# A change to a kernel

A Trainium2 kernel in Tile. Each change is traced through the code before it is run; then its result is given, and at the end why.

## The inputs

From the reference program:

~~~python
kernel_name = 'mk_conv_seq_d1_conv_nchw384_a830e4'
def setup_inputs(seed: int = 0):
    np.random.seed(seed)
    _w = jnp.asarray
    def _rec_inputs():
        import jax
        import jax.numpy as jnp
        _gk = jax.random.key(seed)
        x = -0.0005058 + 1 * jax.random.normal(jax.random.fold_in(_gk, 1), (4, 384, 48, 48), jnp.float32)
        return x
    x = _rec_inputs()
    def _L0_conv_setup():
        import jax, jax.numpy as jnp
        import numpy as np
        from jax import lax
        DIM = 384
        NUM_HEADS = 8
        HEAD_DIM = DIM // NUM_HEADS
        KS = 7
        LN_EPS = 1e-06
        BN_EPS = 1e-05
        def _layernorm(t, g, b):
            mu = jnp.mean(t, axis=-1, keepdims=True)
            var = jnp.mean(jnp.square(t - mu), axis=-1, keepdims=True)
            return (t - mu) * lax.rsqrt(var + LN_EPS) * g + b
        key = jax.random.key(seed)
        ks = jax.random.split(key, 8)
        B, C, H, W = (4, DIM, 48, 48)
        x = jax.random.normal(ks[0], (B, C, H, W), dtype=jnp.float32)
        conv_w = jax.random.normal(ks[1], (C, 1, KS, KS), dtype=jnp.float32) * (1.0 / KS)
        bn_gamma = jnp.ones((C,), jnp.float32)
        bn_beta = jnp.zeros((C,), jnp.float32)
        bn_mean = jnp.zeros((C,), jnp.float32)
        bn_var = jnp.ones((C,), jnp.float32)
        ln_gamma = jnp.ones((C,), jnp.float32)
        ln_beta = jnp.zeros((C,), jnp.float32)
        qkv_w = jax.random.normal(ks[2], (3 * C, C), dtype=jnp.float32) * C ** (-0.5)
        qkv_b = jnp.zeros((3 * C,), jnp.float32)
        proj_w = jax.random.normal(ks[3], (C, C), dtype=jnp.float32) * C ** (-0.5)
        proj_b = jnp.zeros((C,), jnp.float32)
        return dict(x=x, conv_w=conv_w, bn_gamma=bn_gamma, bn_beta=bn_beta, bn_mean=bn_mean, bn_var=bn_var, ln_gamma=ln_gamma, ln_beta=ln_beta, qkv_w=qkv_w, qkv_b=qkv_b, proj_w=proj_w, proj_b=proj_b)
    _L0_conv_all = _L0_conv_setup()
    _L0_conv_in = {k: v for k, v in _L0_conv_all.items() if k in ('conv_w', 'bn_gamma', 'bn_beta', 'bn_mean', 'bn_var', 'ln_gamma', 'ln_beta', 'qkv_w', 'qkv_b', 'proj_w', 'proj_b', )}
    del _L0_conv_all
    return {
        "x": x,
        "L0_conv_conv_w": _L0_conv_in["conv_w"],
        "L0_conv_bn_gamma": _L0_conv_in["bn_gamma"],
        "L0_conv_bn_beta": _L0_conv_in["bn_beta"],
        "L0_conv_bn_mean": _L0_conv_in["bn_mean"],
        "L0_conv_bn_var": _L0_conv_in["bn_var"],
        "L0_conv_ln_gamma": _L0_conv_in["ln_gamma"],
        "L0_conv_ln_beta": _L0_conv_in["ln_beta"],
        "L0_conv_qkv_w": _L0_conv_in["qkv_w"],
        "L0_conv_qkv_b": _L0_conv_in["qkv_b"],
        "L0_conv_proj_w": _L0_conv_in["proj_w"],
        "L0_conv_proj_b": _L0_conv_in["proj_b"],
    }
~~~

## The kernel

This version passes the check below. Parts that the changes do not touch are left out, as marked.

~~~python
from collections import deque
from contextlib import ExitStack
from itertools import chain, cycle
import concourse.bass as bass
import concourse.tile as tile
from concourse import mybir
from concourse.masks import make_identity
from concourse._compat import with_exitstack
F32 = mybir.dt.float32
AF = mybir.ActivationFunctionType
ALU = mybir.AluOpType
AX = mybir.AxisListType
P = 128
NH = 8
HD = 48
KS = 7
LN_EPS = 1e-6
BN_EPS = 1e-5
SAFE = 1e15
RG = 8
BATCH = 6
NSLOT = 12
X_SLOTS = 4, 7
OUT_SLOTS = 5, 8, 10
PE_TAPS = 10
def segments(a: bass.AP):
    heads = a[0:288].rearrange("(c h d) f -> h d c f", c=3, h=2)
    tails = a[288:384].rearrange("(h c r) f -> h r c f", h=2, c=3)
    return [(0, heads[0]), (48, tails[0]), (64, heads[1]), (112, tails[1])]
# ... lines 30 to 46 left out
):
    nc = tc.nc
    B, C, N = x.shape
    W = 48
    H = N // W
    CC = C // P
    G = RG * W
    NG = N // G
    NB = G // P
    NP = NH // 2
    KB = N // P
    SCALE = float(HD) ** -0.5
    HA = HD + 1
    NT = B * NG
    PAD = KS // 2
    const = ctx.enter_context(tc.tile_pool(name="const", bufs=1))
    big = ctx.enter_context(tc.tile_pool(name="big", bufs=1))
    work = ctx.enter_context(tc.tile_pool(name="work", bufs=2))
    dram = ctx.enter_context(tc.tile_pool(name="dram", bufs=2, space=bass.MemoryType.DRAM))
    ps_r = ctx.enter_context(tc.tile_pool(name="ps_r", bufs=3, space=bass.MemoryType.PSUM))
    ps_o = ctx.enter_context(tc.tile_pool(name="ps_o", bufs=1, space=bass.MemoryType.PSUM))
    ps_m = ctx.enter_context(tc.tile_pool(name="ps_m", bufs=1, space=bass.MemoryType.PSUM))
    engines = {mybir.EngineType.PE, mybir.EngineType.DVE, mybir.EngineType.Activation}
    ctx.enter_context(tc.manual_schedule(engines=engines))
    def ring():
        return ps_r.tile([P, 2, 512], F32, tag="r", name="r")
    def bank():
        return ps_m.tile([P, 512], F32, tag="m", name="m")
    def over_chunks(a):
        return a.rearrange("p (o g) -> p o g", o=1).to_broadcast([P, CC, G])
    def load_packed(dst, src, queue=nc.sync, tails=None):
        for p0, piece in segments(src):
            by = tails if tails and p0 % 64 else queue
            by.dma_start(out=dst[p0 : p0 + piece.shape[0]], in_=piece)
    xn = {}
    def load_x(b, g, queue=nc.sync):
        t = big.tile([P, CC, G], F32, tag=f"xn{g}", name=f"xn{b}_{g}")
        load_packed(t, x[b, :, g * G : (g + 1) * G], queue)
        xn[b, g] = t
    slabs = {}
    def load_slab(b, g, tails=None):
        first, end = max(0, g * RG - PAD), min(H, (g + 1) * RG + PAD)
        t = work.tile([P, CC, (RG + 2 * PAD) * W], F32, tag="slab", name=f"slab{b}_{g}")
        load_packed(t[:, :, 0 : (end - first) * W], x[b, :, first * W : end * W], tails=tails)
        slabs[b, g] = (t, first, end)
    loads = ExitStack()
    loads.enter_context(tc.manual_schedule(engines={mybir.EngineType.SP}))
    nc.scalar.preload_act_table_set("natural_log_exp_and_others")
    T0 = KS * KS
    natural = const.tile([P, CC, T0 + 3], F32, tag="natural", name="natural")
    norms = const.tile([P, 6, CC], F32, tag="norms", name="norms")
    vec = const.tile([P, CC, T0 + 3], F32, tag="vec", name="vec")
    cw, shift, gain, beta = vec[:, :, 0:T0], vec[:, :, T0], vec[:, :, T0 + 1], vec[:, :, T0 + 2]
    inv = const.tile([P, CC], F32, tag="inv", name="inv")
    neg_half = const.tile([P, CC], F32, tag="neg_half", name="neg_half")
    qk_vec = const.tile([P, 2, CC], F32, tag="qk_vec", name="qk_vec")
    vbp = const.tile([P, CC, 1], F32, tag="vbp", name="vbp")
    pb = const.tile([P, CC], F32, tag="pb", name="pb")
    ident = const.tile([P, P], F32, tag="ident", name="ident")
    mean_w = const.tile([P, P], F32, tag="mean_w", name="mean_w")
    eps = const.tile([P, 1], F32, tag="eps", name="eps")
    nc.gpsimd.memset(neg_half, -0.5)
    nc.sync.dma_start(out=norms[:, 0:4], in_=bn)
    nc.sync.dma_start(out=norms[:, 4:6], in_=ln)
    taps_in = big.tile([P, CC, T0], F32, tag="kt0", name="taps_in")
    nc.sync.dma_start(out=taps_in, in_=conv_w)
    load_slab(0, 0)
    load_x(0, 0, nc.scalar)
    nc.gpsimd.tensor_scalar_add(inv, norms[:, 3], BN_EPS)
    nc.gpsimd.tensor_tensor(inv, inv, neg_half, ALU.pow)
    make_identity(nc, ident)
    nc.gpsimd.memset(mean_w, 1.0 / C)
    nc.gpsimd.memset(eps, LN_EPS)
    nc.vector.tensor_copy(natural[:, :, T0 + 1 :], norms[:, 4:6].rearrange("p v c -> p c v"))
    nc.vector.tensor_mul(inv, inv, norms[:, 0])
    nc.vector.tensor_mul(natural[:, :, T0], norms[:, 2], inv)
    nc.vector.tensor_sub(natural[:, :, T0], norms[:, 1], natural[:, :, T0])
    for c in range(CC):
        nc.vector.tensor_scalar(
            natural[:, c, 0:T0], taps_in[:, c], inv[:, c : c + 1], None, ALU.mult
        )
    queues = cycle((nc.scalar, nc.gpsimd))
    for c in range(CC):
        for r, n, first in ((0, HD, 0), (64, HD, 1), (48, 16, 6), (112, 16, 7)):
            head = first + 2 * c if first < 6 else first
            ch = head * HD + (16 * c if first >= 6 else 0)
            while n:
                part = min(n, P - ch % P)
                next(queues).dma_start(
                    out=vec[r : r + part, c, :],
                    in_=natural[ch % P : ch % P + part, ch // P, :],
                )
                r, n, ch = r + part, n - part, ch + part
    w_qk = const.tile([P, CC, 2, CC, P], F32, tag="w_qk", name="w_qk")
    w_v = const.tile([P, CC, C], F32, tag="w_v", name="w_v")
    w_o = const.tile([P, CC, C], F32, tag="w_o", name="w_o")
    diagonals = [
        work.tile([P, 2, C], F32, tag="pt", name="pt", bufs=9) for _ in range(PE_TAPS * CC // 6)
    ]
    staged = [
        big.tile([P, CC, C], F32, tag=f"k{NG - 1 - i}", name=f"staged{i}") for i in range(2)
    ]
    load_packed(w_v, qkv_wT[:, 2 * C :])
    load_packed(staged[1], qkv_wT[:, C : 2 * C])
    load_x(0, 1)
    load_packed(staged[0], qkv_wT[:, 0:C])
    for g in range(2, NG):
        load_x(0, g)
    with nc.allow_non_contiguous_dma(reason="a few vectors, once"):
# ... lines 156 to 166 left out
    taps = sorted(range(KS * KS), key=lambda t: (abs(t // KS - PAD), abs(t % KS - PAD)))
    accs = {}
    def window(slab, a, g, first, end, c, tap):
        dy, dx = tap // KS - PAD, tap % KS - PAD
        r0, r1 = max(g * RG, -dy), min((g + 1) * RG, H - dy)
        c0, c1 = max(0, -dx), min(W, W - dx)
        if r0 >= r1:
            return None
        img = slab[:, c, : (end - first) * W].rearrange("p (h w) -> p h w", w=W)
        a = a.rearrange("p (h w) -> p h w", w=W)
        return (
            img[:, r0 + dy - first : r1 + dy - first, c0 + dx : c1 + dx],
            a[:, r0 - g * RG : r1 - g * RG, c0:c1],
        )
    def conv_ops(t):
        b, g = divmod(t, NG)
        if t + 1 < NT:
            load_slab(*divmod(t + 1, NG))
        slab, first, end = slabs[b, g]
        acc = work.tile([P, CC, G], F32, tag="acc", name=f"acc{t}")
        accs[t] = acc
        if t == 0:
            nc.vector.memset(acc, 0.0)
        for tap in taps if t else taps[PE_TAPS:]:
            for c in range(CC):
                part = window(slab, acc[:, c, :], g, first, end, c, tap)
                if not part:
                    continue
                src, dst = part
                weight = cw[:, c, tap : tap + 1]
                if tap == taps[0]:
                    nc.vector.tensor_scalar(
                        dst, src, weight, shift[:, c : c + 1], ALU.mult, ALU.add
                    )
                else:
                    nc.vector.scalar_tensor_tensor(dst, src, weight, dst, ALU.mult, ALU.add)
                yield
    def diagonal(c, i):
        n = c * PE_TAPS + i
        return diagonals[n // 6].rearrange("p i f -> p (i f)")[:, n % 6 * P : n % 6 * P + P]
    def make_diagonals():
        for c in range(CC):
            for i, tap in enumerate(taps[:PE_TAPS]):
                nc.scalar.mul(diagonal(c, i), ident, cw[:, c, tap : tap + 1])
    def first_products(dst, c):
        slab, first, end = slabs[0, 0]
        for i, tap in enumerate(taps[:PE_TAPS]):
            src, part = window(slab, dst, 0, first, end, c, tap)
            nc.tensor.matmul(
                part, lhsT=diagonal(c, i), rhs=src, start=i == 0, stop=i == PE_TAPS - 1
            )
    def spare(t, s, half):
        b, g = divmod(t, NG)
        other = 0.0
        if b + 1 < B and g:
            other += {(3, 1): 2.0, (4, 1): 2.1, (5, 1): 2.0, (8, 0): 2.5}.get((s, half), 0.0)
        if t:
            other += {(2, 0): 0.7, (4, 1): 1.4}.get((s, half), 0.0)
            other += 0.6 if half and s in OUT_SLOTS else 0.0
        if t + 1 < NT:
            first, second = norm_slots(t)
            other += {
                (first - 1, 1): 2.0,
                (first, 1): 2.1,
                (first + 1, 1): 2.0,
                (second + 1, 0): 4.4,
            }.get((s, half), 0.0)
        return max(0.0, 4.0 - other)
    def norm_slots(t):
        return (6, 9) if t else (7, 10)
    points, room = [], []
    for t in range(NT):
        if t % NG == 0 and t:
            points += [("kv", t, g, h) for g in range(NG) for h in range(2)]
            room += [4.0, 2.0, 4.0, 2.0, 4.0, 2.0, 4.0, 4.0, 2.0, 4.0, 4.0, 4.0]
# ... lines 242 to 255 left out
    def convolve(*point):
        for t in share[point]:
            if t not in streams:
                streams[t] = conv_ops(t)
            next(streams[t], None)
    def chunk_sum(src):
        s = work.tile([P, G], F32, tag="sum", name="sum")
        nc.vector.tensor_add(s, src[:, 0, :], src[:, 1, :])
        nc.vector.tensor_add(s, s, src[:, 2, :])
        return s
    def spread_mean(s):
        m = bank()
        nc.tensor.matmul(m[:, :G], lhsT=mean_w, rhs=s, start=True, stop=True)
        return m
    def centre(src, m):
        nc.vector.tensor_sub(src, src, over_chunks(m[:, :G]))
    def squares(src):
        sq = work.tile([P, CC, G], F32, tag="sq", name="sq", bufs=1)
        nc.scalar.activation(sq, src, AF.Square)
        return sq
    def inverse_root(m):
        y = work.tile([P, G], F32, tag="y", name="y", bufs=1)
        u = work.tile([P, G], F32, tag="u", name="u", bufs=1)
        nc.scalar.activation(u, m[:, :G], AF.Ln, bias=eps)
        nc.scalar.activation(y, u, AF.Exp, scale=-0.5)
        nc.scalar.activation(u, y, AF.Square)
        return m, y, u
    few = G // 32
    def sum_out(src):
        s = chunk_sum(src)
        blocks = work.tile([P, G], F32, tag="u", name="blocks", bufs=1)
        part = work.tile([P, few], F32, tag="part", name="part")
        parts = dram.tile([32, 4, few], F32, tag="parts", name="parts")
        four = work.tile([P, 4 * few], F32, tag="four", name="four")
        nc.vector.transpose(blocks, s)
        nc.vector.tensor_reduce(
            part, blocks.rearrange("p (k i) -> p k i", i=32), AX.X, ALU.add
        )
        nc.sync.dma_start(out=parts.rearrange("i q k -> q i k"), in_=part)
        nc.sync.dma_start(
            out=four,
            in_=parts.rearrange("i q k -> i (q k)")
            .rearrange("(o i) f -> o i f", o=1)
            .to_broadcast([4, 32, 4 * few]),
        )
        return four
    def sum_in(four):
        s = work.tile([P, few], F32, tag="few", name="few")
        nc.vector.tensor_reduce(
            s, four.rearrange("p (q k) -> p k q", k=few), AX.X, ALU.add
        )
        return s
    def spread(s):
        y = work.tile([P, G], F32, tag="y", name="y", bufs=1)
        nc.vector.transpose(
            y, s.rearrange("p (k i) -> p k i", i=1).to_broadcast([P, few, 32])
        )
        return y
    def centre_by(src, four):
        y = spread(sum_in(four))
        nc.vector.scalar_tensor_tensor(src, over_chunks(y), -1.0 / C, src, ALU.mult, ALU.add)
    def variance(four):
        s = sum_in(four)
        nc.vector.tensor_scalar(s, s, 1.0 / C, LN_EPS, ALU.mult, ALU.add)
        return s
    def few_root(v):
        y = work.tile([P, few], F32, tag="few_y", name="few_y")
        u = work.tile([P, few], F32, tag="few_u", name="few_u")
        nc.scalar.activation(u, v, AF.Ln)
        nc.scalar.activation(y, u, AF.Exp, scale=-0.5)
        nc.scalar.activation(u, y, AF.Square)
        return v, y, u
    def few_newton(v, y, u):
        nc.vector.tensor_mul(u, u, v)
        nc.vector.scalar_tensor_tensor(u, u, -1.0, y, ALU.add, ALU.mult)
        nc.vector.scalar_tensor_tensor(y, u, -0.5, y, ALU.mult, ALU.add)
        return spread(y)
    def newton(m, y, u):
        nc.vector.scalar_tensor_tensor(u, m[:, :G], eps, u, ALU.add, ALU.mult)
        nc.vector.scalar_tensor_tensor(u, u, -1.0, y, ALU.add, ALU.mult)
        nc.vector.scalar_tensor_tensor(y, u, -0.5, y, ALU.mult, ALU.add)
        return y
    def project(dst, weights, src, n=G):
        for c in range(CC):
            nc.tensor.matmul(dst, lhsT=weights(c), rhs=src(c), start=c == 0, stop=c == CC - 1)
    def gather_tails(dst, src):
        for c in range(CC):
            for r in (0, 64):
                nc.sync.dma_start(
                    out=dst[r + 16 * c : r + 16 * c + 16], in_=src[r + HD : r + 64, c, :]
                )
    keys, values = {}, {}
    def keys_values(b, g):
        src = xn[b, g]
        k = big.tile([P, CC, G], F32, tag=f"k{g}", name=f"k{b}_{g}")
        k3 = big.tile([P, G], F32, tag=f"kt{g}", name=f"kt{b}_{g}")
        v = big.tile([P, NB, NH, HA], F32, tag=f"v{g}", name=f"v{b}_{g}")
        keys[b, g], values[b, g] = (k, k3), v
        nc.gpsimd.memset(v[:, :, :, HD:HA], 1.0)
        for u0 in range(-NB, CC, 2):
            r = ring()
            for j in range(2):
                u = u0 + j
                if u >= 0:
                    project(r[:, j, :G], lambda c: w_qk[:, c, 1, u, :], lambda c: src[:, c, :])
                else:
                    blk = u + NB
                    project(
                        r[:, j, :C],
                        lambda c: src[:, c, blk * P : (blk + 1) * P],
                        lambda c: w_v[:, c, :],
                    )
            for j in range(2):
                u = u0 + j
                if u >= 0:
                    nc.scalar.activation(
                        k[:, u, :], r[:, j, :G], AF.Identity, bias=qkb[:, 1, u : u + 1]
                    )
                else:
                    nc.scalar.copy(
                        v[:, u + NB, :, 0:HD], r[:, j, :C].rearrange("p (h d) -> p h d", d=HD)
                    )
            if u == CC - 1:
                gather_tails(k3, k)
            yield
    qkb = const.tile([P, 2, CC], F32, tag="qkb", name="qkb")
    bias = dram.tile([C, CC], F32, tag="bias", name="bias", bufs=1)
    rows = [None] * CC
    def shift_rows(some):
        r = ring() if len(some) > 1 else None
        for j, i in enumerate(some):
            rows[i] = bank()[0:1, :C] if r is None else r[0:1, j, :C]
            project(
                rows[i],
                lambda c: beta[:, c : c + 1],
                lambda c: staged[i][:, c, :] if i < 2 else w_v[:, c, :],
            )
    def copy_rows(some, row):
        for i in some:
            nc.scalar.copy(row[0:1, :, i], rows[i])
    def scale_values():
        for c in range(CC):
            nc.scalar.mul(w_v[:, c], w_v[:, c], gain[:, c : c + 1])
    def scale_rows(i, c):
        heads = staged[i][:, c, 0:288].rearrange("p (u h d) -> p u h d", h=2, d=HD)
        tails = staged[i][:, c, 288:384].rearrange("p (h u r) -> p h u r", h=2, r=16)
        for h in range(2):
            w = w_qk[:, c, i, :, 64 * h : 64 * h + 64]
            nc.scalar.mul(w[:, :, 0:HD], heads[:, :, h, :], gain[:, c : c + 1])
            nc.scalar.mul(w[:, :, HD:64], tails[:, h, :, :], gain[:, c : c + 1])
    def bias_columns():
        columns = const.tile([P, CC, 3], F32, tag="columns", name="columns")
        with nc.allow_non_contiguous_dma(reason="a few vectors, once"):
            load_packed(columns, bias)
        for i in range(2):
            nc.vector.tensor_add(qkb[:, i, :], qk_vec[:, i, :], columns[:, :, i])
        nc.vector.tensor_add(qkb[:, 0, :], qkb[:, 0, :], beta)
        nc.vector.tensor_add(vbp, vbp, columns[:, :, 2:3])
    def output_bias():
        m = bank()
        for co in range(CC):
            project(
                m[:, co : co + 1],
                lambda c: w_o[:, c, co * P : (co + 1) * P],
                lambda c: vbp[:, c, :],
            )
        nc.vector.tensor_add(pb, pb, m[:, 0:CC])
    queries = {}
    def query_step(t, u, m=None):
        b, g = divmod(t, NG)
        if u == 0:
            q = work.tile([P, CC, G], F32, tag="q", name=f"q{t}")
            q3 = work.tile([P, G], F32, tag="qt", name=f"qt{t}")
            queries[t] = q, q3
        q = queries[t][0]
        m = bank() if m is None else m
        project(m[:, :G], lambda c: w_qk[:, c, 0, u, :], lambda c: xn[b, g][:, c, :])
        nc.scalar.activation(q[:, u, :], m[:, :G], AF.Identity, bias=qkb[:, 0, u : u + 1])
    def query_end(t, rs):
        acc = accs.pop(t)
        q, q3 = queries[t]
        nc.vector.tensor_mul(acc, acc, over_chunks(rs))
        for c in range(CC):
            nc.vector.scalar_tensor_tensor(
                q[:, c, :], acc[:, c, :], gain[:, c : c + 1], q[:, c, :], ALU.mult, ALU.add
            )
        gather_tails(q3, q)
    sums = ps_o.tile([P, 512], F32, tag="o", name="o")
    outputs = {}
    ended = []
    def pair_end():
        if not ended:
            return
        t, p = ended.pop()
        if p == 0:
            ao = work.tile([P, CC, G], F32, tag="ao", name=f"ao{t}")
            ao3 = work.tile([P, G], F32, tag="aot", name=f"aot{t}", bufs=1)
            den = dram.tile([NH, G], F32, tag="den", name=f"den{t}")
            outputs[t] = ao, ao3, den
        ao, ao3, den = outputs[t]
        dst = ao[:, p, :] if p < CC else ao3
        final = t == NT - 1
        if final and p == 0:
            nc.gpsimd.memset(ao, 0.0)
            nc.gpsimd.memset(ao3, 0.0)
        for j in range(2):
            r = 64 * j
            if final and j:
                nc.vector.tensor_copy(dst[r : r + HA], sums[r : r + HA, :G])
            else:
                nc.scalar.copy(dst[r : r + HA], sums[r : r + HA, :G])
            nc.sync.dma_start(out=den[2 * p + j : 2 * p + j + 1], in_=dst[r + HD : r + HA])
        if p == NP - 1 and not final:
            for c in range(CC):
                for r in (0, 64):
                    nc.sync.dma_start(
                        out=ao[r + HD : r + 64, c, :], in_=ao3[r + 16 * c : r + 16 * c + 16]
                    )
    def reciprocals(t, h0, h1):
        few = NH * G // P
        n = (h1 - h0) * G // few
        rd = work.tile([P, few], F32, tag="rd", name="rd")[0:n]
        nc.sync.dma_start(
            out=rd, in_=outputs[t][2][h0:h1].rearrange("h (k f) -> (h k) f", f=few)
        )
        nc.vector.reciprocal(rd, rd)
        for bound, op in ((SAFE, ALU.is_le), (1 / SAFE, ALU.is_ge)):
            nc.vector.scalar_tensor_tensor(inside[0:n], rd, bound, inside[0:n], op, ALU.mult)
        return rd
    def divide(t, n=NH):
        rb = work.tile([P, CC, G], F32, tag="rb", name="rb", bufs=1)
        rden = dram.tile([NH, G], F32, tag="rden", name=f"rden{t}")
# ... lines 488 to 504 left out
    def load_residual(t):
        b, g = divmod(t, NG)
        xr = work.tile([P, CC, G], F32, tag="xr", name=f"xr{t}", bufs=1)
        nc.sync.dma_start(
            out=xr, in_=x[b, :, g * G : (g + 1) * G].rearrange("(c p) n -> p c n", p=P)
        )
        residuals[t] = xr
    def output_step(t, co):
        ao = outputs[t][0]
        m = bank()
        project(m[:, :G], lambda c: w_o[:, c, co * P : (co + 1) * P], lambda c: ao[:, c, :])
        finish(t, co, m[:, :G])
    def finish(t, co, m):
        b, g = divmod(t, NG)
        xr = residuals[t]
        nc.vector.scalar_tensor_tensor(
            xr[:, co, :], m, pb[:, co : co + 1], xr[:, co, :], ALU.add, ALU.add
        )
        nc.sync.dma_start(
            out=out[b, co * P : (co + 1) * P, g * G : (g + 1) * G], in_=xr[:, co, :]
        )
    weighing = []
    def scores(t, s):
# ... lines 528 to 531 left out
        for kb in range(k0, k0 + BATCH):
# ... lines 533 to 541 left out
            pt = work.tile([P, 2, G], F32, tag="pt", name="pt", bufs=9)
# ... lines 543 to 547 left out
    def weigh():
        t, p, batch = weighing.pop(0)
        for kb, pt in batch:
            for j in range(2):
                r = 64 * j
                nc.tensor.matmul(
                    sums[r : r + HA, :G],
                    lhsT=values[t // NG, kb // NB][:, kb % NB, 2 * p + j, :],
                    rhs=pt[:, j, :],
                    start=kb == 0,
                    stop=kb == KB - 1,
                )
        if batch[-1][0] == KB - 1:
            ended.append((t, p))
    streams[1] = conv_ops(1)
    early = chain(conv_ops(0), streams[1])
    def convolve_first(n):
        for _ in range(n):
            next(early, None)
    r = ring()
    products = r[:, 0, :G], r[:, 1, :G], sums[:, :G]
    def add_products(c):
        a = accs[0][:, c, :]
        nc.vector.scalar_tensor_tensor(a, products[c], shift[:, c : c + 1], a, ALU.add, ALU.add)
    make_diagonals()
    first_products(products[0], 0)
    convolve_first(14)
    src = xn[0, 0]
    m = spread_mean(chunk_sum(src))
    convolve_first(3)
    centre(src, m)
    row = work.tile([P, C, CC], F32, tag="rb", name="row", bufs=1)
    shift_rows((2,))
    first_products(products[1], 1)
    sq = squares(src)
    copy_rows((2,), row)
    scale_values()
    convolve_first(4)
    m = spread_mean(chunk_sum(sq))
    root = inverse_root(m)
    shift_rows((1, 0))
    copy_rows((1, 0), row)
    nc.sync.dma_start(out=bias.rearrange("(o c) i -> o c i", o=1), in_=row[0:1])
    convolve_first(4)
    nc.vector.tensor_mul(src, src, over_chunks(newton(*root)))
    for c in range(CC):
        scale_rows(1, c)
    add_products(0)
    add_products(1)
    convolve_first(2)
    s = chunk_sum(xn[0, 1])
    for g in range(NG):
        making = keys_values(0, g)
        src = xn[0, g + 1] if g + 1 < NG else accs[0]
        m = spread_mean(s)
        centre(src, m)
        sq = squares(src)
        next(making)
        convolve_first(3)
        m = spread_mean(chunk_sum(sq))
        root = inverse_root(m)
        if g == 0:
            bias_columns()
        next(making)
        if g == NG - 1:
            r, r2 = ring(), ring()
            for u, m in enumerate((r[:, 0], r[:, 1], r2[:, 0])):
                query_step(0, u, m)
        convolve_first(7)
        rs = newton(*root)
        if g + 1 < NG:
            nc.vector.tensor_mul(src, src, over_chunks(rs))
        else:
            query_end(0, rs)
        next(making)
        if g == 0:
            first_products(products[2], 2)
        if g < CC:
            scale_rows(0, g)
        convolve_first(6)
        if g == 1:
            add_products(2)
        if g + 2 <= NG:
            s = chunk_sum(xn[0, g + 2] if g + 2 < NG else accs[0])
    for t in range(NT):
        b, g = divmod(t, NG)
        if g == 0 and b:
            weigh()
            pair_end()
            src = xn[b, NG - 1]
            for gk in range(NG):
                making = keys_values(b, gk)
                next(making)
                if gk == 4:
                    rs = few_newton(*root)
                    nc.vector.tensor_mul(src, src, over_chunks(rs))
                convolve("kv", t, gk, 0)
                next(making)
                if gk == 3:
                    root = few_root(variance(four))
                convolve("kv", t, gk, 1)
                if gk == 0:
                    four = sum_out(src)
                if gk == 1:
                    centre_by(src, four)
                if gk == 2:
                    four = sum_out(sq)
                next(making)
                if gk == 1:
                    sq = squares(src)
        following = t + 1 < NT
        coming = None
        sent = {}
        first, second = norm_slots(t)
        for s in range(NSLOT):
            scores(t, s)
            if s == 2 and t:
                rb = divide(t - 1)
            if s == 0 and not following:
                ending = big.tile([P, CC, G], F32, tag="xn0", name="ending")
                nc.gpsimd.memset(ending[:, 0, :], 0.0)
                for j in range(2):
                    r = 64 * j
                    nc.sync.dma_start(
                        out=ending[r : r + HD, 0, :], in_=proj_wT[(6 + j) * HD : (7 + j) * HD]
                    )
                    nc.gpsimd.tensor_copy(
                        ending[:, 1, r : r + 64], ident[:, r + HD : r + HA].to_broadcast([P, 64])
                    )
            if s == NSLOT - 1 and not following:
                load_residual(t)
                rb = divide(t, 6)
            if s == X_SLOTS[1] + 1 and coming is not None:
                rs = few_newton(*root)
                nc.vector.tensor_mul(coming, coming, over_chunks(rs))
            if s == second + 1 and following:
                query_end(t + 1, few_newton(*root))
            if s == X_SLOTS[0] + 1 and coming is not None:
                sq = squares(coming)
            if s == first + 1 and following:
                sq = squares(accs[t + 1])
            if (s == X_SLOTS[1] and coming is not None) or (s == second and following):
                v = variance(sent.pop("x" if s == X_SLOTS[1] else "local"))
            convolve("slot", t, s, 0)
            if s == 0:
                if t:
                    load_residual(t - 1)
                if b + 1 < B:
                    load_x(b + 1, g)
                    coming = xn[b + 1, g - 1] if g else None
            if s < CC and following:
                query_step(t + 1, s)
            if t == 0 and s == CC:
                output_bias()
            if s in OUT_SLOTS and t:
                output_step(t - 1, OUT_SLOTS.index(s))
            if weighing[0][0] != t or s:
                weigh()
            if (s == X_SLOTS[1] and coming is not None) or (s == second and following):
                root = few_root(v)
            convolve("slot", t, s, 1)
            if s == X_SLOTS[0] and coming is not None:
                centre_by(coming, sent.pop("x"))
            if s == first and following:
                centre_by(accs[t + 1], sent.pop("local"))
            if s == OUT_SLOTS[0] - 1 and t:
                ao = outputs[t - 1][0]
                nc.vector.tensor_mul(ao, ao, rb)
            if s == NSLOT - 1 and not following:
                ao = outputs[t][0]
                nc.vector.tensor_mul(ao, ao, rb)
            if s == X_SLOTS[0] - 1 and coming is not None:
                sent["x"] = sum_out(coming)
            if s == first - 1 and following:
                sent["local"] = sum_out(accs[t + 1])
            if s == X_SLOTS[0] + 1 and coming is not None:
                sent["x"] = sum_out(sq)
            if s == first + 1 and following:
                sent["local"] = sum_out(sq)
    weigh()
    pair_end()
    ao, ao3, _ = outputs[NT - 1]
    r, r2 = ring(), ring()
    parts = r[:, 0, :G], r[:, 1, :G], r2[:, 0, :G]
    def first_six(co):
        for c in range(CC):
            nc.tensor.matmul(
                parts[co],
                lhsT=w_o[:, c, co * P : (co + 1) * P],
                rhs=ao[:, c, :],
                start=c == 0,
                stop=False,
            )
    def last_two(co):
        nc.tensor.matmul(
            parts[co],
            lhsT=ending[:, 0, co * P : (co + 1) * P],
            rhs=ao3,
            start=False,
            stop=True,
        )
# ... lines 749 to 764 left out
def conv_attention(tc: tile.TileContext, *args):
    nc = tc.nc
    few = NH * RG * 48 // P
    with tc.tile_pool(name="keep", bufs=1) as keep:
        inside = keep.tile([P, few], F32, tag="inside", name="inside")
        outside = keep.tile([P, few], F32, tag="outside", name="outside")
        ones = keep.tile([P, 1], F32, tag="ones_col", name="ones_col")
        total = keep.tile([1, 1], F32, tag="total", name="total")
        flag = keep.tile([1, 1], mybir.dt.int32, tag="flag", name="flag")
# ... lines 774 to 776 left out
        def count(m):
            nc.vector.tensor_scalar(outside, inside, 0.5, None, ALU.is_lt)
            counts.append(m[0:1, :few])
            nc.tensor.matmul(counts[0], lhsT=ones, rhs=outside, start=True, stop=True)
        def decide():
            nc.vector.tensor_reduce(total, counts[0], AX.X, ALU.add)
            nc.vector.tensor_copy(flag, total)
# ... lines 784 to 802 left out
):
    nc = tc.nc
    B, C, N = x.shape
    W = 48
    H = N // W
    CC = C // P
    G = RG * W
    NG = N // G
    NB = G // P
    NP = NH // 2
    KB = N // P
    SCALE = float(HD) ** -0.5
    HA = HD + 1
    KP = 64 + HA
    const = ctx.enter_context(tc.tile_pool(name="const", bufs=1))
    work = ctx.enter_context(tc.tile_pool(name="work", bufs=2))
    kv = ctx.enter_context(tc.tile_pool(name="kv", bufs=NG + 1))
    ps_s = ctx.enter_context(tc.tile_pool(name="ps_s", bufs=2, space=bass.MemoryType.PSUM))
    ps_o = ctx.enter_context(tc.tile_pool(name="ps_o", bufs=1, space=bass.MemoryType.PSUM))
    ps_m = ctx.enter_context(tc.tile_pool(name="ps_m", bufs=3, space=bass.MemoryType.PSUM))
    def psum():
        return ps_m.tile([P, 512], F32, tag="m", name="pm")
    x_tiles = {}
    def load_x(b):
        t = const.tile([P, CC, N], F32, tag="x", name=f"x{b}")
        for c in range(CC):
            nc.sync.dma_start(out=t[:, c, :], in_=x[b, c * P : (c + 1) * P, :])
        x_tiles[b] = t
    load_x(0)
    ident = const.tile([P, P], F32, tag="ident", name="ident")
    make_identity(nc, ident)
    neg_half = const.tile([P, NB], F32, tag="neg_half", name="neg_half")
    nc.gpsimd.memset(neg_half, -0.5)
    def load(name, src, shape):
        t = const.tile(shape, F32, tag=name, name=name)
        nc.scalar.dma_start(out=t, in_=src)
        return t
    cw = load("cw", conv_w, [P, CC, KS * KS])
# ... lines 841 to 844 left out
    ln_p = const.tile([P, 2, NP], F32, tag="ln_p", name="ln_p")
    qkb = const.tile([P, 2, NP], F32, tag="qkb", name="qkb")
    nc.gpsimd.memset(ln_p, 0.0)
    nc.gpsimd.memset(qkb, 0.0)
    ones = const.tile([1, NP], F32, tag="ones", name="ones")
# ... lines 850 to 856 left out
    w_qk = const.tile([P, CC, 2, NH, 64], F32, tag="w_qk", name="w_qk")
    w_v = const.tile([P, CC, C], F32, tag="w_v", name="w_v")
    w_o = const.tile([P, CC, C], F32, tag="w_o", name="w_o")
    nc.gpsimd.memset(w_qk, 0.0)
    for c in range(CC):
        rows = qkv_wT[c * P : (c + 1) * P, :]
# ... lines 863 to 869 left out
    inv = const.tile([P, CC], F32, tag="inv", name="inv")
    shift = const.tile([P, CC], F32, tag="shift", name="shift")
# ... lines 872 to 878 left out
    def normalized(src, dst):
        xt = work.tile([P, NB, C], F32, tag="xt", name="xt")
        st = work.tile([P, NB, nc.vector.BN_STATS_DIM], F32, tag="st", name="st")
        mv = work.tile([P, NB, nc.vector.BN_AGGR_DIM], F32, tag="mv", name="mv")
        rs = work.tile([P, NB], F32, tag="rs", name="rs")
# ... lines 884 to 907 left out
    def x_normalized(b, g):
        xs = x_tiles[b]
        kept = {}
        def dst(xt, blk):
            kept["xn"] = xt
            return xt[:, blk, :].rearrange("p (h d) -> p h d", d=HD)
# ... lines 914 to 916 left out
        xnT = work.tile([P, CC, G], F32, tag="xnT", name="xnT")
# ... lines 918 to 931 left out
        return xnT
    def pair_projection(xnT, which, p, dst):
        ps = psum()
        for c in range(CC):
            nc.tensor.matmul(
                ps[:, :G],
                lhsT=w_qk[:, c, which, 2 * p : 2 * p + 2, :].rearrange("p h d -> p (h d)"),
                rhs=xnT[:, c, :],
                start=c == 0,
                stop=c == CC - 1,
            )
        nc.scalar.activation(dst, ps[:, :G], AF.Identity, bias=qkb[:, which, p : p + 1])
    keys, values = {}, {}
    def kv_part(b, g):
        xnT = yield from x_normalized(b, g)
        k = kv.tile([P, NP, G], F32, tag="k", name=f"k{b}_{g}")
        v = kv.tile([P, NB, NH, HA], F32, tag="v", name=f"v{b}_{g}")
# ... lines 949 to 969 left out
    taps = sorted(range(KS * KS), key=lambda t: t != KS * KS // 2)
    queries, residuals = {}, {}
    def q_part(b, g):
        xs = x_tiles[b]
        xr = work.tile([P, CC, G], F32, tag="xr", name=f"xr{b}_{g}")
        nc.gpsimd.tensor_copy(xr, xs[:, :, g * G : (g + 1) * G])
        residuals[b, g] = xr
        acc = work.tile([P, CC, G], F32, tag="acc", name="acc", bufs=1)
# ... lines 978 to 997 left out
        lt = work.tile([P, NB, NH, 64], F32, tag="lt", name="lt", bufs=1)
# ... lines 999 to 1005 left out
        for p in range(NP):
            q = work.tile([P, G], F32, tag="q", name=f"q{b}_{g}_{p}", bufs=2 * NP)
# ... lines 1008 to 1022 left out
    def max_part(b, g, p):
        q = queries[b, g][p]
        part = work.tile([P, 2 * NB, NG], F32, tag="part", name="part")
# ... lines 1026 to 1040 left out
        neg = work.tile([P, 2 * NB], F32, tag="neg", name="neg")
        nc.vector.tensor_reduce(neg, part, AX.X, ALU.max, negate=True)
        tp = psum()
        nc.tensor.transpose(tp[: 2 * NB, :P], neg, ident)
        negT = work.tile([2 * NB, P], F32, tag="negT", name="negT")
# ... lines 1046 to 1054 left out
    def pair_output(b, g, p, osb):
        if p == 0:
            outputs[b, g] = work.tile([P, NB, NH, HD], F32, tag="ao", name="ao", bufs=1)
# ... lines 1058 to 1066 left out
        rden = work.tile([P, NB, 2, 1], F32, tag="rden", name="rden")
# ... lines 1068 to 1074 left out
    def group_output(b, g):
        ao = outputs.pop((b, g))
        xr = residuals.pop((b, g))
        aoT = work.tile([P, CC, G], F32, tag="aoT", name="aoT", bufs=1)
# ... lines 1079 to 1106 left out
    def advance(n):
        for _ in range(n):
            while behind:
                try:
                    next(behind[0])
                    break
                except StopIteration:
                    behind.popleft()
            else:
                return
    def finish():
        while behind:
            advance(1)
    def attention(b, g, p, ahead, units):
        q = queries[b, g][p]
        o = ps_o.tile([P, 512], F32, tag="o", name="o")
        osb = work.tile([P, G], F32, tag="osb", name="osb")
        nc.gpsimd.memset(osb[32:64, :], 0.0)
        def weigh(kb, pt):
            for j in range(2):
                r = 64 * j
                nc.tensor.matmul(
                    o[r : r + HA, :G],
                    lhsT=values[b, kb // NB][:, kb % NB, 2 * p + j, :],
                    rhs=pt[:, j, :],
                    start=kb == 0,
                    stop=kb == KB - 1,
                )
        last = None
        for kb in range(KB):
            s = ps_s.tile([P, 2, 512], F32, tag="s", name="s")
# ... lines 1138 to 1147 left out
            pt = work.tile([P, 2, G], F32, tag="pt", name="pt", bufs=3)
# ... lines 1149 to 1169 left out
        for _ in max_part(b, 0, 0):
# ... lines 1171 to 1193 left out
def kernel(**inputs):
# ... lines 1195 to 1198 left out
    B, C, H, W = x.shape
    def given(name):
        return np.asarray(inputs["L0_conv_" + name])
    def by_channel(*names):
        return np.stack([given(n) for n in names]).reshape(len(names), -1, P).transpose(2, 0, 1)
    def by_pair(v):
        return v.reshape(-1, NH // 2, 2, HD).transpose(2, 3, 0, 1)
    qkv_b = given("qkv_b")
    ln = np.stack([given("ln_gamma"), given("ln_beta")])
# ... lines 1208 to 1221 left out
    for name, a in laid.items():
        a = np.ascontiguousarray(a)
        arrays[f"in_{name}_dram"] = a
        args.append(
            nc.dram_tensor(
# ... lines 1227 to 1229 left out
    args.append(nc.dram_tensor("out_0_dram", (B, C, H * W), F32, kind="ExternalOutput").ap())
# ... lines 1231 to 1235 left out
~~~

## The check

Each version is built for the chip and then run in the instruction-level simulator with its race detector on. The run must end, and the outputs must be finite and agree with the reference within bounds. A version can fail by a data race, a semaphore race, a deadlock, NaN or inf, wrong values, a read of memory that it has not written, or a refusal by the build. The simulator fills memory that was never written with NaN and refuses most reads of bytes that still belong to an earlier tile. Tile gives a tile its slot at its first write; tiles of one tag take their slots in the order in which the code first writes them, while other ready work may be reordered; a deadlock over slots is found when the kernel is built.

## Change 1, to the kernel above

~~~diff
--- before.py
+++ after.py
@@ -79,9 +79,9 @@
             by = tails if tails and p0 % 64 else queue
             by.dma_start(out=dst[p0 : p0 + piece.shape[0]], in_=piece)
     xn = {}
-    def load_x(b, g, queue=nc.sync):
+    def load_x(b, g):
         t = big.tile([P, CC, G], F32, tag=f"xn{g}", name=f"xn{b}_{g}")
-        load_packed(t, x[b, :, g * G : (g + 1) * G], queue)
+        load_packed(t, x[b, :, g * G : (g + 1) * G])
         xn[b, g] = t
     slabs = {}
     def load_slab(b, g, tails=None):
@@ -90,7 +90,9 @@
         load_packed(t[:, :, 0 : (end - first) * W], x[b, :, first * W : end * W], tails=tails)
         slabs[b, g] = (t, first, end)
     loads = ExitStack()
-    loads.enter_context(tc.manual_schedule(engines={mybir.EngineType.SP}))
+    loads.enter_context(
+        tc.manual_schedule(engines={mybir.EngineType.SP, mybir.EngineType.Pool})
+    )
     nc.scalar.preload_act_table_set("natural_log_exp_and_others")
     T0 = KS * KS
     natural = const.tile([P, CC, T0 + 3], F32, tag="natural", name="natural")
@@ -106,17 +108,17 @@
     mean_w = const.tile([P, P], F32, tag="mean_w", name="mean_w")
     eps = const.tile([P, 1], F32, tag="eps", name="eps")
     nc.gpsimd.memset(neg_half, -0.5)
-    nc.sync.dma_start(out=norms[:, 0:4], in_=bn)
-    nc.sync.dma_start(out=norms[:, 4:6], in_=ln)
-    taps_in = big.tile([P, CC, T0], F32, tag="kt0", name="taps_in")
-    nc.sync.dma_start(out=taps_in, in_=conv_w)
-    load_slab(0, 0)
-    load_x(0, 0, nc.scalar)
-    nc.gpsimd.tensor_scalar_add(inv, norms[:, 3], BN_EPS)
-    nc.gpsimd.tensor_tensor(inv, inv, neg_half, ALU.pow)
     make_identity(nc, ident)
     nc.gpsimd.memset(mean_w, 1.0 / C)
     nc.gpsimd.memset(eps, LN_EPS)
+    nc.sync.dma_start(out=norms[:, 0:4], in_=bn)
+    nc.scalar.dma_start(out=norms[:, 4:6], in_=ln)
+    taps_in = big.tile([P, CC, T0], F32, tag="kt0", name="taps_in")
+    nc.scalar.dma_start(out=taps_in, in_=conv_w)
+    load_slab(0, 0)
+    load_x(0, 0)
+    nc.gpsimd.tensor_scalar_add(inv, norms[:, 3], BN_EPS)
+    nc.gpsimd.tensor_tensor(inv, inv, neg_half, ALU.pow)
     nc.vector.tensor_copy(natural[:, :, T0 + 1 :], norms[:, 4:6].rearrange("p v c -> p c v"))
     nc.vector.tensor_mul(inv, inv, norms[:, 0])
     nc.vector.tensor_mul(natural[:, :, T0], norms[:, 2], inv)
@@ -125,7 +127,7 @@
         nc.vector.tensor_scalar(
             natural[:, c, 0:T0], taps_in[:, c], inv[:, c : c + 1], None, ALU.mult
         )
-    queues = cycle((nc.scalar, nc.gpsimd))
+    queues = cycle((nc.gpsimd, nc.scalar, nc.gpsimd))
     for c in range(CC):
         for r, n, first in ((0, HD, 0), (64, HD, 1), (48, 16, 6), (112, 16, 7)):
             head = first + 2 * c if first < 6 else first
@@ -204,14 +206,15 @@
     def diagonal(c, i):
         n = c * PE_TAPS + i
         return diagonals[n // 6].rearrange("p i f -> p (i f)")[:, n % 6 * P : n % 6 * P + P]
-    def make_diagonals():
-        for c in range(CC):
-            for i, tap in enumerate(taps[:PE_TAPS]):
-                nc.scalar.mul(diagonal(c, i), ident, cw[:, c, tap : tap + 1])
-    def first_products(dst, c):
+    def make_diagonals(c, first=0, end=PE_TAPS):
+        for i in range(first, end):
+            nc.scalar.mul(diagonal(c, i), ident, cw[:, c, taps[i] : taps[i] + 1])
+    coming_products = deque((c, i) for c in range(CC) for i in range(PE_TAPS))
+    def first_products(n):
         slab, first, end = slabs[0, 0]
-        for i, tap in enumerate(taps[:PE_TAPS]):
-            src, part = window(slab, dst, 0, first, end, c, tap)
+        for _ in range(n):
+            c, i = coming_products.popleft()
+            src, part = window(slab, products[c], 0, first, end, c, taps[i])
             nc.tensor.matmul(
                 part, lhsT=diagonal(c, i), rhs=src, start=i == 0, stop=i == PE_TAPS - 1
             )
@@ -233,7 +236,7 @@
             }.get((s, half), 0.0)
         return max(0.0, 4.0 - other)
     def norm_slots(t):
-        return (6, 9) if t else (7, 10)
+        return (6, 9) if t else (8, 10)
     points, room = [], []
     for t in range(NT):
         if t % NG == 0 and t:
@@ -266,6 +269,10 @@
     def spread_mean(s):
         m = bank()
         nc.tensor.matmul(m[:, :G], lhsT=mean_w, rhs=s, start=True, stop=True)
+        return m
+    def spread_sum(src):
+        m = bank()
+        project(m[:, :G], lambda c: mean_w, lambda c: src[:, c, :])
         return m
     def centre(src, m):
         nc.vector.tensor_sub(src, src, over_chunks(m[:, :G]))
@@ -379,7 +386,6 @@
                 gather_tails(k3, k)
             yield
     qkb = const.tile([P, 2, CC], F32, tag="qkb", name="qkb")
-    bias = dram.tile([C, CC], F32, tag="bias", name="bias", bufs=1)
     rows = [None] * CC
     def shift_rows(some):
         r = ring() if len(some) > 1 else None
@@ -390,9 +396,20 @@
                 lambda c: beta[:, c : c + 1],
                 lambda c: staged[i][:, c, :] if i < 2 else w_v[:, c, :],
             )
-    def copy_rows(some, row):
-        for i in some:
-            nc.scalar.copy(row[0:1, :, i], rows[i])
+    def rows_out(some):
+        row = work.tile([P, C, CC], F32, tag="rb", name="row", bufs=1)
+        row = row.rearrange("p c n -> p (c n)")[0:1, 0 : C * len(some)]
+        row = row.rearrange("o (c n) -> o c n", n=len(some))
+        for j, i in enumerate(some):
+            nc.scalar.copy(row[:, :, j], rows[i])
+        bias = dram.tile([C, len(some)], F32, tag=f"bias{some[0]}", name="bias", bufs=1)
+        columns = const.tile(
+            [P, CC, len(some)], F32, tag=f"columns{some[0]}", name=f"columns{some[0]}"
+        )
+        nc.sync.dma_start(out=bias.rearrange("(o c) i -> o c i", o=1), in_=row)
+        with nc.allow_non_contiguous_dma(reason="a few vectors, once"):
+            load_packed(columns, bias)
+        return columns
     def scale_values():
         for c in range(CC):
             nc.scalar.mul(w_v[:, c], w_v[:, c], gain[:, c : c + 1])
@@ -403,14 +420,12 @@
             w = w_qk[:, c, i, :, 64 * h : 64 * h + 64]
             nc.scalar.mul(w[:, :, 0:HD], heads[:, :, h, :], gain[:, c : c + 1])
             nc.scalar.mul(w[:, :, HD:64], tails[:, h, :, :], gain[:, c : c + 1])
-    def bias_columns():
-        columns = const.tile([P, CC, 3], F32, tag="columns", name="columns")
-        with nc.allow_non_contiguous_dma(reason="a few vectors, once"):
-            load_packed(columns, bias)
-        for i in range(2):
-            nc.vector.tensor_add(qkb[:, i, :], qk_vec[:, i, :], columns[:, :, i])
+    def key_bias(columns):
+        nc.vector.tensor_add(qkb[:, 1, :], qk_vec[:, 1, :], columns[:, :, 0])
+        nc.vector.tensor_add(vbp, vbp, columns[:, :, 1:2])
+    def query_bias(columns):
+        nc.vector.tensor_add(qkb[:, 0, :], qk_vec[:, 0, :], columns[:, :, 0])
         nc.vector.tensor_add(qkb[:, 0, :], qkb[:, 0, :], beta)
-        nc.vector.tensor_add(vbp, vbp, columns[:, :, 2:3])
     def output_bias():
         m = bank()
         for co in range(CC):
@@ -569,66 +584,75 @@
     def add_products(c):
         a = accs[0][:, c, :]
         nc.vector.scalar_tensor_tensor(a, products[c], shift[:, c : c + 1], a, ALU.add, ALU.add)
-    make_diagonals()
-    first_products(products[0], 0)
-    convolve_first(14)
+    make_diagonals(0)
+    first_products(3)
+    convolve_first(2)
     src = xn[0, 0]
-    m = spread_mean(chunk_sum(src))
-    convolve_first(3)
+    m = spread_sum(src)
+    first_products(4)
+    convolve_first(4)
     centre(src, m)
-    row = work.tile([P, C, CC], F32, tag="rb", name="row", bufs=1)
+    sq = squares(src)
+    make_diagonals(1, 0, PE_TAPS // 2)
+    convolve_first(4)
+    m = spread_sum(sq)
+    root = inverse_root(m)
     shift_rows((2,))
-    first_products(products[1], 1)
-    sq = squares(src)
-    copy_rows((2,), row)
+    shift_rows((1,))
+    first_products(5)
     scale_values()
-    convolve_first(4)
-    m = spread_mean(chunk_sum(sq))
-    root = inverse_root(m)
-    shift_rows((1, 0))
-    copy_rows((1, 0), row)
-    nc.sync.dma_start(out=bias.rearrange("(o c) i -> o c i", o=1), in_=row[0:1])
+    columns = rows_out((1, 2))
     convolve_first(4)
     nc.vector.tensor_mul(src, src, over_chunks(newton(*root)))
+    make_diagonals(1, PE_TAPS // 2)
     for c in range(CC):
         scale_rows(1, c)
-    add_products(0)
-    add_products(1)
-    convolve_first(2)
-    s = chunk_sum(xn[0, 1])
     for g in range(NG):
+        last = g == NG - 1
+        src = accs[0] if last else xn[0, g + 1]
         making = keys_values(0, g)
-        src = xn[0, g + 1] if g + 1 < NG else accs[0]
+        next(making)
+        convolve_first(8 if last else 4)
+        if g == 0:
+            add_products(0)
+        if g == 3:
+            add_products(1)
+            query_bias(columns)
+        if last:
+            add_products(2)
+        s = chunk_sum(src)
+        if g == 0:
+            key_bias(columns)
+        if last:
+            next(making)
         m = spread_mean(s)
+        convolve_first(4)
         centre(src, m)
         sq = squares(src)
-        next(making)
+        if not last:
+            next(making)
         convolve_first(3)
         m = spread_mean(chunk_sum(sq))
         root = inverse_root(m)
-        if g == 0:
-            bias_columns()
         next(making)
-        if g == NG - 1:
+        if g == 1:
+            shift_rows((0,))
+            columns = rows_out((0,))
+            make_diagonals(2)
+        if 0 < g <= CC:
+            scale_rows(0, g - 1)
+        if last:
             r, r2 = ring(), ring()
             for u, m in enumerate((r[:, 0], r[:, 1], r2[:, 0])):
                 query_step(0, u, m)
-        convolve_first(7)
+        else:
+            first_products(4 if g < 4 else len(coming_products))
+        convolve_first(8)
         rs = newton(*root)
-        if g + 1 < NG:
+        if last:
+            query_end(0, rs)
+        else:
             nc.vector.tensor_mul(src, src, over_chunks(rs))
-        else:
-            query_end(0, rs)
-        next(making)
-        if g == 0:
-            first_products(products[2], 2)
-        if g < CC:
-            scale_rows(0, g)
-        convolve_first(6)
-        if g == 1:
-            add_products(2)
-        if g + 2 <= NG:
-            s = chunk_sum(xn[0, g + 2] if g + 2 < NG else accs[0])
     for t in range(NT):
         b, g = divmod(t, NG)
         if g == 0 and b:
@@ -681,12 +705,12 @@
                 rs = few_newton(*root)
                 nc.vector.tensor_mul(coming, coming, over_chunks(rs))
             if s == second + 1 and following:
-                query_end(t + 1, few_newton(*root))
+                query_end(t + 1, few_newton(*root) if t else newton(*root))
             if s == X_SLOTS[0] + 1 and coming is not None:
                 sq = squares(coming)
             if s == first + 1 and following:
                 sq = squares(accs[t + 1])
-            if (s == X_SLOTS[1] and coming is not None) or (s == second and following):
+            if (s == X_SLOTS[1] and coming is not None) or (s == second and following and t):
                 v = variance(sent.pop("x" if s == X_SLOTS[1] else "local"))
             convolve("slot", t, s, 0)
             if s == 0:
@@ -699,16 +723,20 @@
                 query_step(t + 1, s)
             if t == 0 and s == CC:
                 output_bias()
+            if t == 0 and s in (first, second):
+                m = spread_mean(sent.pop("local"))
             if s in OUT_SLOTS and t:
                 output_step(t - 1, OUT_SLOTS.index(s))
             if weighing[0][0] != t or s:
                 weigh()
             if (s == X_SLOTS[1] and coming is not None) or (s == second and following):
-                root = few_root(v)
+                root = few_root(v) if t else inverse_root(m)
+            if s == first and t == 0:
+                centre(accs[1], m)
             convolve("slot", t, s, 1)
             if s == X_SLOTS[0] and coming is not None:
                 centre_by(coming, sent.pop("x"))
-            if s == first and following:
+            if s == first and following and t:
                 centre_by(accs[t + 1], sent.pop("local"))
             if s == OUT_SLOTS[0] - 1 and t:
                 ao = outputs[t - 1][0]
@@ -719,11 +747,11 @@
             if s == X_SLOTS[0] - 1 and coming is not None:
                 sent["x"] = sum_out(coming)
             if s == first - 1 and following:
-                sent["local"] = sum_out(accs[t + 1])
+                sent["local"] = (sum_out if t else chunk_sum)(accs[t + 1])
             if s == X_SLOTS[0] + 1 and coming is not None:
                 sent["x"] = sum_out(sq)
             if s == first + 1 and following:
-                sent["local"] = sum_out(sq)
+                sent["local"] = (sum_out if t else chunk_sum)(sq)
     weigh()
     pair_end()
     ao, ao3, _ = outputs[NT - 1]
~~~

### Trace

1. Hunks in order.
 - `load_x` loses its queue argument. The load-phase manual schedule gains Pool.
 - `norms[:, 4:6]` and `taps_in` move to the scalar queue. The Pool memsets and `make_identity` move ahead of `inv`. The cycle of issuing queues becomes gpsimd, scalar, gpsimd.
 - `make_diagonals(c, first, end)` and `first_products(n)` are split, fed by a deque of 30 (c, i) pairs.
 - `norm_slots(0)` becomes (8, 10).
 - `spread_sum` is new: three matmuls into the "m" bank.
 - `rows_out` replaces `copy_rows`, using tag "rb", DRAM tags bias1/bias0 and const tags columns1/columns0. `key_bias` and `query_bias` replace `bias_columns`.
 - The opening sequence and the g loop are reordered.
 - The t == 0 slots use `chunk_sum`, `spread_mean`, `centre`, `inverse_root` and `newton` in place of the DRAM-based sums.

2. Setup. Do the `inv` operations still follow their load? `tensor_scalar_add(inv, norms[:, 3], BN_EPS)` comes after `nc.sync.dma_start(out=norms[:, 0:4], in_=bn)` in the code, and the dependency is tracked. The Pool work moved ahead of it (`make_identity` and the memsets) needs no load. The Pool-issued DMAs read `natural`, which DVE writes from `inv`, and `inv` comes earlier on Pool. No cycle here.

3. Deque. The opening calls pop 3 + 4 + 5 = 12 pairs: ten of c = 0, then (1,0) and (1,1). `make_diagonals(1, 0, 5)` stands before the third call. At g = 0 four pops take (1,2) to (1,5), and index 5 is made by `make_diagonals(1, 5)` before the loop. At g = 1, 2 and 3 the count goes 20, 24, 28, and at g = 4 the last 2 go. `make_diagonals(2)` is at g = 1, before index 20 is used at g = 2. `add_products(0)` at g = 0, `(1)` at g = 3 and `(2)` at g = 5 each follow their stop matmul.

4. `rows_out` shapes. `row` is [P, 384, 3], flattened to 1152. For two rows the slice is 0:768, viewed as [1, 384, 2]; for one row it is 0:384. The source `rows[i]` is [1, 384]. `bias` is [384, 2], and `columns` is [P, 3, 2]. `key_bias` takes index 0 (row 1, keys) and 1:2 (row 2, values), matching `(1, 2)`. `query_bias` at g = 3 reads the columns of `rows_out((0,))` from g = 1. The contents agree.

5. PSUM slots in the opening. `ps_m` has `bufs=1`, so `bank()` has one slot under tag "m". The first `spread_sum(src)` tile is freed by `centre`. The second, `m = spread_sum(sq)`, is read by Ln in `inverse_root` and by DVE in `newton`, which stands after `rows_out`. Does that hold up `shift_rows((2,))` for ever? DVE has only four convolution steps before `newton`, and `newton` needs the ACT outputs issued before `scale_values`. DVE can get there without the PE matmuls of `shift_rows`. The slot is then released: a stall only.

6. Next come `shift_rows((2,))` and `shift_rows((1,))`. In `shift_rows`, `r = ring() if len(some) > 1 else None` gives None for both, so each takes `rows[i] = bank()[0:1, :C]`. Call these tiles M2 (values row) and M1 (keys row). Both want the one "m" slot. M2 is written first, in code order. M1's first matmul needs M2 released, which needs M2's last reader.

7. Who reads M2? Only `nc.scalar.copy(row[:, :, j], rows[i])` in `columns = rows_out((1, 2))`. The loop is `for j, i in enumerate(some)`: trip j = 0 copies `rows[1]` (M1), trip j = 1 copies `rows[2]` (M2). The removed code differed: `shift_rows((2,))` was followed by `copy_rows((2,), row)`, and `shift_rows((1, 0))` used a ring tile.

8. Could ACT take the M2 copy first? `engines = {mybir.EngineType.PE, mybir.EngineType.DVE, mybir.EngineType.Activation}` is entered with `manual_schedule` for the whole body, so ACT's code order is kept. The Trainium skill's page on PSUM also states that the ScalarE queue is strict FIFO, so a blocked head is not passed. The cycle:
 - the ACT copy of M1 waits for PE's matmuls into M1;
 - those matmuls wait for the "m" slot held by M2;
 - M2 is released only after the ACT copy of M2, which is behind the copy of M1.

9. Might a second slot exist? "r" has 3 × 2 banks, "o" has 1 and "m" has 1: 8 banks, the whole PSUM. `bufs=1` is explicit, and no `bufs` override is given in `bank()`. Might M1 and M2 be one tile? Each `bank()` call makes a new `ps_m.tile`. The cycle holds on every schedule.

10. The remaining places. `shift_rows((0,))` at g = 1 takes one bank. Its predecessor, the variance tile, is freed by `newton(*root)` on DVE, behind `convolve_first(8)`, and no DVE step there waits for that row. Its copy follows alone. The second `row` under "rb" waits only for the first row's DMA.

11. `staged[0]` uses tag k5. Its last reads, `scale_rows(0, g - 1)` for g = 1 to 3, precede `keys_values(0, 5)`. `staged[1]` (k4) is read before the loop. At t = 0 the mean tile of s = 8 is freed by `centre` in the same slot. The tile of s = 10 is read by `newton` at s = 11, and no other `bank()` call falls between. `query_end` at s = 11 gets `newton(*root)` with a root from `inverse_root(m)`, matching its three values. The lines of `scores` and `divide` are left out in part, and the cycle of step 8 does not rest on them.

12. Weighing. Values, shapes and order of the other changes trace clean. The one fault is certain: two single-row tiles share the single "m" slot, while ACT is told to read the second-written one first. It is met in the opening, before any output, and a slot deadlock is found when the kernel is built. The forecast is a deadlock.

Verdict before the run: it deadlocks (chance of passing: 3 in 100).

### Result

The version deadlocked.

~~~text
DeadlockException: Deadlock detected!
Tile v1_0_5820 (needed by I-5821, InstMemset from kernel.py::361) is waiting for a slot of tag 'v0' of pool 'big' (bufs=1); all of that tag's slots are held by v0_0_321.
Tile v1_1_5875 (needed by I-5876, InstMemset from kernel.py::361) is waiting for a slot of tag 'v1' of pool 'big' (bufs=1); all of that tag's slots are held by v0_1_406.
Tile v1_2_5926 (needed by I-5927, InstMemset from kernel.py::361) is waiting for a slot of tag 'v2' of pool 'big' (bufs=1); all of that tag's slots are held by v0_2_515.
Tile v1_3_5982 (needed by I-5983, InstMemset from kernel.py::361) is waiting for a slot of tag 'v3' of pool 'big' (bufs=1); all of that tag's slots are held by v0_3_601.
Tile v1_4_6037 (needed by I-6038, InstMemset from kernel.py::361) is waiting for a slot of tag 'v4' of pool 'big' (bufs=1); all of that tag's slots are held by v0_4_690.
Tile v1_5_6087 (needed by I-6088, InstMemset from kernel.py::361) is waiting for a slot of tag 'v5' of pool 'big' (bufs=1); all of that tag's slots are held by v0_5_770.
Tile m_272 (needed by I-273, InstMatmult from kernel.py::347) is waiting for a slot of tag 'm' (without tag= or offset=, a tile's tag is its name) of pool 'ps_m' (bufs=1); all of that tag's slots are held by m_268.
Tile slab0_2_804 (needed by I-805, InstDMACopy from kernel.py::80) is waiting for a slot of tag 'slab' of pool 'work' (bufs=2); all of that tag's slots are held by slab0_0_112, slab0_1_226.
Tile xn1_0_921 (needed by I-922, InstDMACopy from kernel.py::80) is waiting for a slot of tag 'xn0' of pool 'big' (bufs=1); all of that tag's slots are held by xn0_0_117.
Tile xn1_1_1689 (needed by I-1690, InstDMACopy from kernel.py::80) is waiting for a slot of tag 'xn1' of pool 'big' (bufs=1); all of that tag's slots are held by xn0_1_163.
Tile xr1_2533 (needed by I-2534, InstDMACopy from kernel.py::523) is waiting for a slot of tag 'xr' of pool 'work' (bufs=1); all of that tag's slots are held by xr0_1687.
[cut]
~~~

## Trying a fix

Steps 6 to 8 found it: `m_272`, needed by I-273 at `kernel.py::347`, is the keys row; `m_268`, three matmuls earlier, is the values row. A ring tile gives both rows a bank, leaving copy order and column indices unchanged. The message's tail is cut.

~~~diff
--- before.py
+++ after.py
@@ -598,6 +598,5 @@
     m = spread_sum(sq)
     root = inverse_root(m)
-    shift_rows((2,))
-    shift_rows((1,))
+    shift_rows((2, 1))
     first_products(5)
     scale_values()
~~~

Both rows are written before `scale_values` and neither needs the slot "m", so ACT may copy row 1 first. The ring has three slots: `products` holds one until g = 3, and the rows hold one until their two copies, leaving one for `keys_values`. The 117 steps of `conv_ops(0)` end exactly before `add_products(2)`. The remaining risk is a fault in the reordered loop or in left-out lines that the first deadlock hid. Chance of passing: 85 in 100.

The patched version passed the check.

The run confirms the forecast: both rows in one ring tile close the deadlock, and no hidden fault stopped the patched version, which was not run on a chip. The patch cures the fault for the check. It gives up one ring slot until both copies are done, and keeps `rows_out`, the split bias columns and the reordered opening. `shift_rows((0,))` takes a single bank and `rows_out((0,))` copies that row alone, so these two calls need no mending.

## Why change 1 failed

The rule is that no read of a tile which holds the only slot of its tag may wait, through data or through the code order of an engine, for an instruction that needs the next tile of that tag. It comes from the code (`bufs=1` and `manual_schedule`) and from the message. Before the change, `copy_rows((2,), row)` came ahead of the other two rows, and `shift_rows((1, 0))` took a ring tile with a bank for each row.

On a chip. The build stops while the instructions are being ordered, so no program exists and nothing reaches a chip.

The trace in hindsight. The forecast of a deadlock was right, and steps 6 to 8 decided it. Recounted: 3 × 2 + 1 + 1 = 8 banks; 12 pops in the opening, then 16, 20, 24, 28 and 30; 384 × 3 = 1152 elements in `row`. The message settles the doubt of step 9 about a second slot, since it prints `bufs=1` and one holder. Step 5's reading of the variance tile as only a stall fits it too. The slots at t = 0 in step 11 were first put to the test by the patched version, whose pass agrees with them. The conclusion did not rest on left-out lines.

To carry over. When tiles written one after another go through a tag with one slot and an engine kept in code order reads them, compare the order in which the tiles are written with the order in which they are read. Every read of the first-written tile on that engine must come before any instruction there that needs the second, and must not wait for the second through another engine either.
